# A change to a kernel

A Trainium2 kernel in raw Bass. Each change is traced through the code before it is run; then its result is given, and at the end why.

## The inputs

From the reference program:

~~~python
kernel_name = 'mk_recurrent_d2_jaxref_r8_cf61c7'
~~~

The reference program's inputs, by name, type and shape:

~~~text
L0_attn_x: float32 [1, 1024, 512]
L0_attn_Wqk_w: float32 [128, 512]
L0_attn_Wqk_b: float32 [128]
L0_attn_Wv_w: float32 [64, 512]
L0_attn_Wv_b: float32 [64]
L0_attn_Wo_w: float32 [512, 64]
L0_attn_Wo_b: float32 [512]
L0_ffn_W_base: float32 [512, 512]
L0_ffn_b_base: float32 [512]
L0_ffn_W_router: float32 [8, 512]
L0_ffn_A: float32 [8, 16, 512]
L0_ffn_B: float32 [8, 512, 16]
L1_attn_Wq: float32 [4096, 512]
L1_attn_Wk: float32 [1024, 512]
L1_attn_Wv: float32 [1024, 512]
L1_attn_Wo: float32 [512, 4096]
L1_attn_q_norm_w: float32 [128]
L1_attn_k_norm_w: float32 [128]
L1_ffn_w_up_codes: int32 [704512]
L1_ffn_w_up_absmax: float32 [11008]
L1_ffn_b_up: float32 [1376]
L1_ffn_w_up_lora_a: float32 [512, 16]
L1_ffn_w_up_lora_b: float32 [16, 1376]
L1_ffn_w_down_codes: int32 [704512]
L1_ffn_w_down_absmax: float32 [11008]
L1_ffn_b_down: float32 [512]
L1_ffn_w_down_lora_a: float32 [1376, 16]
L1_ffn_w_down_lora_b: float32 [16, 512]
~~~

## The kernel

This version passes the check below. Parts that the changes do not touch are left out, as marked.

~~~python
import math
import numpy as np
import concourse.bass as bass
from concourse import mybir
from contextlib import ExitStack
F32 = mybir.dt.float32
F32R = mybir.dt.float32r
I32 = mybir.dt.int32
ALU = mybir.AluOpType
ACT = mybir.ActivationFunctionType
AX = mybir.AxisListType
P = 128
TOK, D = 1024, 512
# ... lines 14 to 16 left out
HKV, GRP, HD = 8, 4, 128
# ... lines 18 to 72 left out
DELTA_AT = {0: (3,), 1: (4,), 2: (5,), 3: (6,), 4: (7,), 5: (8,), 6: (9, 10)}
# ... lines 74 to 98 left out
def couples(x):
# ... lines 100 to 102 left out
    if x < 7:
        even = k - 1 if k <= 2 else k
        odd = k if k <= 4 else k + 1
        return ("MM", 1, 2 * even), ("MM", 1, 2 * odd + 1), {2: ("MM", 1, 4), 4: ("MM", 1, 11)}.get(x)
# ... lines 107 to 118 left out
def unit_items(x):
    pre, post = FILL.get(x, ([], []))
    first, second, extra = couples(x) if x <= 23 else (None, None, None)
    seq = [("ST", 0)] + ([first] if first else []) + ([("PV", x - 1)] if x else [])
    seq += pre + [("ST", 1)] + ([second] if second else []) + ([("XB", 0)] if x == 0 else [])
    if x in (7, 15, 23):
        return seq + [("SH", x // NT + 1)] + post + head_items(x - EARLY_X)
    return seq + post + head_items(x - EARLY_X) + ([extra] if extra else [])
M_AT = {("SH", 0): 0}
_k = 1
for _i in [i for x in range(NBX) for i in unit_items(x)]:
    if _i[0] in ("MM", "SH", "OS", "OH", "XT"):
        M_AT[_i] = _k
        _k += 2 if _i[0] == "MM" else 1
M_END = _k
H_AT = {}
for _i in sorted((i for i in M_AT if i[0] in ("OH", "XT")), key=M_AT.get):
    H_AT[_i] = len(H_AT)
STEPS = NT * HKV
LOOP = 2 * NT
LOOPS = STEPS // LOOP
ORDER = (0, 7, 1, 6, 2, 5, 3, 4)
def block_of(n):
    return ORDER[n % NT]
def slot_items(n):
    j = n % NT
    nk = block_of(n) + 1
    s1, s2, kv = n + 1 < STEPS, n + 2 < STEPS, n + NT < STEPS
    seq = []
    def put(*names, when=True):
        if when:
            seq.extend(names)
    def keys(*kbs):
        put(*[("T", kb) for kb in kbs if kb < nk])
    def weights(kind, *ks):
        put(*[("CH", kind, k) for k in ks], when={"K": j == 0 < n and kv, "W": j == 1, "Q": j == 5 and kv}[kind])
    def ffn(at, *what):
        put(*what, when=n == at)
    def head(a, *what):
        put(*[(x, a) for x in what], when=s1)
# ... lines 159 to 172 stand in the diff
    put("KS", when=kv)
    put("IV", when=s2)
    head(2, "S")
    if j % 2 == 0:
        head(1, "EX", "NR")
        keys(1)
# ... lines 179 to 185 stand in the diff
        put("DA")
        ffn(STEPS - 2, ("FV", 0))
        ffn(STEPS - 4, ("FA", 2), ("FA", 3), ("FZ", 1))
        keys(2, 3)
    else:
        keys(1)
        ffn(STEPS - 1, ("FU", 1))
        head(1, "EX", "NR")
        head(3, "S")
        keys(2)
        ffn(STEPS - 1, ("FV", 1))
        weights("W", 2)
        head(2, "EX", "NR")
        keys(3)
        weights("W", 3)
        weights("Q", 2, 3)
# ... lines 202 to 216 stand in the diff
T_LN0, T_OUT = 0, 24
TAIL = [("KV", 0), ("OS", 4), ("KV", 1), ("VL", 0), ("OH", 4), ("OS", 5), ("KV", 2), ("VL", 1), ("WO", 4),
        ("OH", 5), ("OS", 6), ("KV", 3), ("SC", 0), ("LS", 4), ("WO", 5), ("OH", 6), ("OS", 7), ("VL", 2),
        ("SC", 1), ("KT", 0), ("LA", 4), ("LS", 5), ("WO", 6), ("OH", 7), ("SC", 2), ("KT", 1), ("XT", 4),
        ("LA", 5), ("LS", 6), ("WO", 7), ("PQ", 0), ("VL", 3), ("SC", 3), ("KT", 2), ("XT", 5), ("LA", 6),
        ("LS", 7), ("KV", 4), ("KT", 3), ("XT", 6), ("VL", 4), ("SQ", 0), ("LA", 7), ("KV", 5), ("SC", 4),
        ("QT", 0), ("XT", 7), ("VL", 5), ("KT", 4), ("KV", 6), ("SC", 5), ("PQ", 1), ("KT", 5), ("KV", 7),
        ("VL", 6), ("SC", 6), ("KT", 6), ("S0", 0), ("VL", 7), ("SC", 7), ("KT", 7), ("SQ", 1), ("QT", 1)]
KV_FREE = {}
for _x in TAIL:
    if _x[0] in ("VL", "SC"):
        KV_FREE[_x] = len(KV_FREE)
def kv_bank(b):
    return b % 2, b % 4 // 2 * 512
T_AT = {}
for _x in TAIL:
    if _x[0] in ("OS", "OH", "XT", "KT", "QT"):
        T_AT[_x] = T_OUT + len(T_AT)
T_BASE = T_OUT + len(T_AT)
S_PRO = 16
S_BASE = S_PRO + 4
W_BASE = len(W_AT)
PV_BASE = UNITS * NT
OT_BASE = 0
EX_PRO = 0
EX_BASE = EX_PRO + 4
C_PRO = {("K", 0, 0): 0, ("K", 0, 1): 1, ("Q", 0, 0): 2, ("Q", 0, 1): 3, ("Q", 0, 2): 4, ("Q", 0, 3): 5,
         ("K", 1, 0): 6, ("K", 1, 1): 7}
def _tables():
    t, s, w, pv = T_BASE, S_BASE, W_BASE, PV_BASE
    c = len(C_PRO)
    sq = 8
    at = {}
    for k in range(4):
        at[-3, ("CH", "Q", k)] = C_PRO["Q", 0, k]
    for k in range(2):
        at[0, ("CH", "K", k)] = C_PRO["K", 1, k]
    for n in range(STEPS):
        for x in slot_items(n):
# ... lines 256 to 258 left out
            elif x == "QK":
                at[n, "QT"] = t
                t += 1
                if n + NT < STEPS:
# ... lines 263 to 270 left out
            elif x == "PQ":
                at[n, x] = w
                w += 1
                sq += 4 + (n + NT < STEPS)
# ... lines 275 to 281 left out
AT, T_LAST, S_END, W_END, PV_END, NCHUNK = _tables()
T_UP1, T_LAST = T_LAST, T_LAST + 1
def up_at(u):
    return AT[STEPS - 1, "UP"] if u == 0 else T_UP1 if u == 1 else T_UP1 + u
# ... lines 286 to 306 left out
class Tally:
# ... lines 308 to 314 left out
    def link(self, ins):
        self.done(ins)
        self.settle()
def slots(eng, slot):
    for n in range(STEPS):
        slot(0, n)
def program(nc, x, w0, w1, codes, absmax, lora, consts, rows, rel, out):
    with ExitStack() as ctx:
# ... lines 323 to 330 left out
        G = sb("G", [P, NT * D])
# ... lines 332 to 339 left out
        DQ = sb("DQ", [P, 4, DQN])
# ... lines 341 to 379 left out
        CODES = DQ[:, 0, :].bitcast(I32)
# ... lines 381 to 385 left out
        T = [ctx.enter_context(nc.psum_tensor(f"T{k}", [P, 512], F32)) for k in range(2)]
# ... lines 387 to 466 left out
        stack_high = sem("stack_high")
# ... lines 468 to 514 left out
        def _(sp):
# ... lines 516 to 584 left out
            def load_tile(j):
                if j >= 4:
                    sp.wait_ge(fw_split, j - 3)
                sp.dma_start(STAGE[j % 4], wd_dram[:, j * 1024:(j + 1) * 1024]).then_inc(in_fw[j % 4], 16)
            def load_codes(chunk):
                if chunk:
                    sp.wait_ge(dq_selected, chunk)
                else:
                    sp.wait_ge(w_free, W_AT["WO", NT - 1] + 1)
                sp.dma_start(CODES, codes[chunk * P:(chunk + 1) * P, :]).then_inc(in_codes, 16)
            def load_absmax(chunk):
                sp.wait_ge(dq_selected, chunk + 1)
                sp.dma_start(DQ[:, 3, :], absmax[chunk * P:(chunk + 1) * P, :]).then_inc(in_absmax, 16)
            def slot(g, i):
# ... lines 599 to 603 left out
                if jj == 1 and i > 1:
                    load_absmax(i // 4 - 1)
                if known == 0 and isinstance(g, int):
                    w1_first("K", 1, 0)
                    w1_first("K", 1, 1)
                if j == 1:
                    w1_next("W", g, i, 2)
                    w1_next("W", g, i, 3)
                if not isinstance(g, int) or known < STEPS - NT:
                    if j == 2:
                        w1_next("Q", g, i + 3, 0)
                        w1_next("Q", g, i + 3, 1)
                    if j == 5:
                        w1_next("Q", g, i, 2)
                        w1_next("Q", g, i, 3)
                if (not isinstance(g, int) or known < STEPS - 2 * NT) and j == 6:
                    w1_next("K", g, i + 2, 0)
                    w1_next("K", g, i + 2, 1)
                if j == 0:
                    w1_next("W", g, i + 1, 0)
                    w1_next("W", g, i + 1, 1)
                if jj == 1 and i > 1:
                    load_codes(i // 4)
                    sp.wait_ge(dq_scaled, i // 4 + 1)
                    sp.dma_start(wd_dram[:, bass.ds((i // 4 - 1) * DQN, DQN)], DQ[:, 1, :]).then_inc(out_dq, 16)
                if known == STEPS - 6:
                    sp.wait_ge(lora_zero, 2)
                    copies3(columns(0, KT), lora[:, L_LA:L_LA + 512].rearrange("p (k n) -> p k n", k=KT)[:, :, 0:RANK1])
                    copies3(columns(KT * STACK, FT),
                            lora[:, L_DLA:L_DLA + FT * P].rearrange("p (k n) -> p k n", k=FT)[:, :, 0:RANK1])
                    copies3(lambda c: VSF[c:c + RANK1, :], lora[0:RANK1, L_DLB:L_DLB + D])
                if known == STEPS - 4:
                    sp.wait_ge(lora_zero, 3)
                    copies3(lambda c: RAWF[c:c + RANK1, 0:FT * P], lora[0:RANK1, L_LB:L_LB + FT * P])
                if known == STEPS - 3:
                    sp.wait_ge(stack_low, 2)
                    sp.wait_ge(out_dq, 16 * (4 * 1024 // DQN + 2))
                    load_tile(0)
                if known == STEPS - 1:
                    sp.wait_ge(s_free, S_END - S_PRO)
                    load_tile(1)
                    sp.wait_ge(t_full, AT[STEPS - 2, "last"] + 1)
                    load_tile(2)
                    load_tile(3)
                if i == STEPS - 1:
                    load_absmax(i // 4)
            slots(sp, slot)
            sp.wait_ge(t_full, AT[STEPS - 1, "last"] + 1)
# ... lines 652 to 669 stand in the diff
                tt = t % 4
                sp.wait_ge(out_done, t + 1)
                sp.dma_start(out[t * P:(t + 1) * P, :], PBF[:, (8 + tt) * D:(9 + tt) * D]).then_inc(out_y[tt], 16)
                if t == 3:
                    for u in range(4, NT):
                        sp.wait_ge(out_y[u - 4], 16)
                        sp.dma_start(PBF[:, (4 + u) * D:(5 + u) * D], x1_dram[u * P:(u + 1) * P, :])\
                            .then_inc(in_x1[u - 4], 16)
            for tt in range(4):
                sp.wait_ge(out_y[tt], 32)
        @block.gpsimd
        def _(pool):
            e = nc.gpsimd
            ch = Tally(pool, p_chain, p_passed)
            def low_half(q, hi, lo, n, np_=P):
                hold(pool, w_high, q + 1, p_passed)
                e.tensor_tensor(r(lo, n, np_), RAW[0:np_, q % 2, 0:n], rf(hi, n, np_), ALU.subtract).then_inc(split, 1)
            def rstd(t, bias=False):
                k = t % 2
                hold(pool, var_ready, t + 1, p_passed)
                ch.link(e.tensor_scalar(VE[:, k:k + 1], MV[:, k, 1:2], 1.0, LN_EPS, ALU.mult, ALU.add))
                root = e.tensor_tensor(RSTD[:, k:k + 1], VE[:, k:k + 1], C[:, C_EXP:C_EXP + 1], ALU.pow)
                if bias:
                    ch.link(root)
                    ch.link(e.tensor_tensor(NB[:, k:k + 1], MV[:, k, 0:1], RSTD[:, k:k + 1], ALU.mult))
                    root = e.tensor_scalar(NB[:, k:k + 1], NB[:, k:k + 1], -1.0, 0.0, ALU.mult, ALU.add)
                root.then_inc(rstd_ready, 1)
            def divide(m, a, L, count, scale):
                k = m % 2 * 4 + a
                hold(pool, exp_done, count, p_passed)
                ch.link(e.tensor_tensor(RI[:, k:k + 1], SM[:, k:k + 1], C[:, C_EXP + 5:C_EXP + 6], ALU.pow))
                e.tensor_scalar(pb(m, a, 0, L), pb(m, a, 0, L), RI[:, k:k + 1], scale,
                                ALU.mult, ALU.mult).then_inc(probs_ready, 1)
            def inverse_rms(g, m, count, n):
                k = m % 2
                hold(pool, squares, count, p_passed)
                ch.link(e.tensor_scalar(SQB[:, k, 0:n], SQ[:, k, 0:n], 1.0 / HD, RMS_EPS, ALU.mult, ALU.add))
                ch.link(e.tensor_tensor(SQC[:, k, 0:n], SQB[:, k, 0:n], C[:, C_EXP:C_EXP + n], ALU.pow))
                e.tensor_tensor(INV[:, k, 0:n], SQC[:, k, 0:n], C[:, bass.ds(g * 5 + C_ISL, n)], ALU.mult)\
                    .then_inc(inv_ready, 1)
            def inverse_k(b):
                hold(pool, squares0, b + 1, p_passed)
                ch.link(e.tensor_scalar(SQK[:, 1, b:b + 1], SQK[:, 0, b:b + 1], 1.0 / HD, RMS_EPS, ALU.mult, ALU.add))
# ... lines 713 to 734 left out
            ch.link(e.tensor_tensor(c1, c1, tri, ALU.mult))
            ch.link(e.tensor_tensor(CMP[:, 0, :], CMP[:, 0, :], CMP[:, 1, :], ALU.add))
            w = CMP[:, 0, :].rearrange("p (n j) -> p n j", j=NEXP)
            h4, h2 = (CMP[:, 1, 0:256].rearrange("p (n j) -> p n j", j=4), CMP[:, 1, 256:384].rearrange("p (n j) -> p n j", j=2))
            ch.link(e.tensor_tensor(h4, w[:, :, 0:4], w[:, :, 4:8], ALU.add))
            ch.link(e.tensor_tensor(h2, h4[:, :, 0:2], h4[:, :, 2:4], ALU.add))
# ... lines 741 to 747 left out
            def shift0(u):
# ... lines 749 to 752 left out
                ch.link(e.tensor_copy(hi, MX[:, :]))
                hi = hi.bitcast(F32).rearrange("p (b h) -> p b h", b=4)
                ch.link(e.tensor_copy(rows_[:, :, :, 24], hi))
# ... lines 756 to 761 left out
            def gate0(t):
                hold(pool, y_tanh, t + 1, p_passed)
                g = G[:, t * D:(t + 1) * D]
                ch.link(e.tensor_tensor(TMP[t % 2], TMP[t % 2], g, ALU.mult))
# ... lines 766 to 806 left out
            def slot(g, i):
# ... lines 808 to 810 left out
                for it in slot_items(known):
                    if it == "V":
# ... lines 813 to 817 left out
                        ch.link(e.tensor_copy(kv(group, vh, P), KVS[:, k, HD:2 * HD]))
# ... lines 819 to 823 left out
                    elif it == "DD" and i % 4 == 1 and i > 1:
                        hold(pool, in_absmax, i // 4 * 16, p_passed)
                        e.tensor_tensor(DQ[:, 1, :], DQ[:, 1, :], DQ[:, 3, :], ALU.mult).then_inc(dq_scaled, 1)
                    elif it == "IV":
                        n = 5 if known + NT < STEPS else 4
# ... lines 829 to 857 left out
        def _(act):
# ... lines 859 to 1016 left out
            def lines(g, i, part):
                jj = i % 4
                todo = {(1, 0): (0, 1), (1, 1): (2,), (2, 0): (4, 3), (2, 1): (5,), (3, 0): (6,), (3, 1): (7,)}
                for ln in todo.get((jj, part), ()):
                    chunk = g * 4 + i // 4
                    to = {0: 1, 4: 2}.get(ln, 3)
                    if ln == 0:
                        act.wait_ge(in_codes, (chunk + 1) * 16)
                        act.wait_ge(out_dq, chunk * 16 + 16)
                    if ln > 1 and to == 3:
                        act.wait_ge(line_used, chunk * 6 + {2: 1, 3: 2, 5: 3, 6: 4, 7: 5}[ln])
                    if ln == 1:
                        act.wait_ge(dq_scaled, chunk + 1)
                    sc, bi = LINES[ln]
                    e.activation(DQ[:, to, :], CODES, ACT.Copy, scale=sc, bias=bi).then_inc(line, 1)
            def slot(g, i):
# ... lines 1033 to 1035 left out
                for it in slot_items(known):
                    if it[0] == "T":
                        kb = it[1]
                        c = at(g, i, ("PV", kb))
                        act.wait_ge(t_full, at(g, i, it) + 1)
                        act.wait_ge(pv_done, c - 2)
                        e.activation(r(PT + AT[i, ("PV", kb)] % 3 * 1024, 512), T[AT[known, it] % 2][:, :],
                                     ACT.Copy).then_inc(t_act, 1)
                    elif it[0] == "EX":
                        exp1(i + 1, it[1], L, at(g, i, ("S", it[1])) + (1 - S_PRO))
                    elif it == "PQ":
                        sum_squares(i + 2, w_full, at(g, i, "PQ") + 1, WB)
                    elif it == "WO":
                        act.wait_ge(t_act, at(g, i, "WO"))
                        act.sem_inc(t_act, 1)
                    elif it == "PKV":
                        if known == 0:
                            act.wait_ge(out_x1[3], 16)
                        copy_kv(i + 2, at(g, i, "PKV") + 1, T[AT[known, "PKV"] % 2])
                    elif it == "KS":
                        squares_k(i + 2, at(g, i, "PKV") + 1)
                    elif it == "QN":
                        if known + NT < STEPS:
                            scale_k(i + 2, n0 + 3, at(g, i - 1, "KT") + 1 if known else T_BASE)
                    elif it == "QK":
                        high_q(i + 2, at(g, i, "QT") + 1, T[AT[known, "QT"] % 2])
                        if (known, "KT") in AT:
                            high_k(i // NT + 1, i % NT, at(g, i, "KT") + 1, T[AT[known, "KT"] % 2])
                    elif it == "E":
                        act.wait_ge(pv_done, at(g, i, ("PV", block_of(i))) + 1)
                        e.activation(r(OT + i % 2 * 1024, 512), VB[:, :], ACT.Copy).then_inc(ot_high, 1)
                    elif it[0] == "CH":
                        kind, c = it[1], it[2]
                        if c == 0 and kind == "K":
                            act.wait_ge(t_full, at(g, i - 1, "PKV") + 1)
                        elif c == 0 and kind == "W":
                            act.wait_ge(t_full, at(g, i - 1, "WO") + 1)
                        act.wait_ge(in_raw[(QL1 + AT[known, it]) % 2], raw_count(g, i, it))
                        e.activation(w1_view(kind, c, W_H), raw_view(kind, QL1 + AT[known, it]), ACT.Copy).then_inc(w_high, 1)
                    elif it[0] == "FA":
                        x = it[1]
# ... lines 1077 to 1085 stand in the diff
                    elif it == "UP":
                        relu(0)
                    elif it == "DA":
# ... lines 1089 to 1096 stand in the diff
            def relu(u):
                k, j = up_at(u), u % FT
                act.wait_ge(t_full, k + 1)
                if u >= 2:
                    act.wait_ge(t_free, up_at(u - 2) + 1)
                if u == FT - 1:
                    act.wait_ge(pad_set, 1)
                e.activation(PBF[:, 2048 + u % 2 * 512:2560 + u % 2 * 512], T[k % 2][:, :], ACT.Relu,
                             bias=C[:, C_BUP + j:C_BUP + j + 1]).then_inc(t_act, 1)
            def tanh1(u):
                act.wait_ge(d_full, u + 1)
                if u >= 4:
                    act.wait_ge(y_scaled, u - 3)
                e.activation(DQ[:, u % 4, 0:D], y_psum(u), ACT.Tanh, scale=0.5).then_inc(y_tanh, 1)
            slots(act, slot)
            relu(1)
# ... lines 1113 to 1126 stand in the diff
        def _(dve):
            e = nc.vector
            ch = Tally(dve, v_chain, v_passed)
            def stats(t, src):
                k = t % 2
                ch.link(e.bn_stats(ST[:, k, :], src))
                e.bn_aggr(MV[:, k, :], ST[:, k, :]).then_inc(var_ready, 1)
            def apply(t, src, slot_):
                k = t % 2
                dve.wait_ge(var_ready, t + 1)
                dve.wait_ge(rstd_ready, t + 1)
                e.tensor_scalar(slot_, src, MV[:, k, 0:1], RSTD[:, k:k + 1], ALU.subtract, ALU.mult)\
                    .then_inc(xn_ready, 1)
            def low_xt(k, t):
                dve.wait_ge(t_act, k + 1)
                e.tensor_tensor(XT[:, 1, :, t * P:(t + 1) * P], T[k % 2][:, :].rearrange("p (k n) -> p k n", k=KT),
                                XT[:, 0, :, t * P:(t + 1) * P].bitcast(F32), ALU.subtract).then_inc(t_free, 1)
            dve.wait_ge(in_const, 16)
            ch.done(e.tensor_scalar(QKW[:, 0:1], C[:, C_QKW:C_QKW + 1], 1.0 / math.sqrt(HD), None, ALU.mult))
            e.memset(CMP[:, 0, 0:8], 0.0).then_inc(dq_scaled, 1)
            ch.done(e.tensor_copy(QKW[:, 1:2], C[:, C_QKW + 1:C_QKW + 2]))
            ch.done(e.tensor_scalar(SLC[:, :], C[:, C_SLOPE:C_SLOPE + 4], -1.0, None, ALU.mult))
            lq, lk = C[:, C_MASK + 1:C_MASK + 2], C[:, C_MASK + 3:C_MASK + 4]
            ch.link(e.tensor_tensor(MS[:, 0:1], lq, lk, ALU.mult))
            ch.done(e.tensor_tensor(MS[:, 1:2], C[:, C_MASK:C_MASK + 1], MS[:, 0:1], ALU.add))
            ch.done(e.tensor_tensor(MS[:, 2:3], lq, MS[:, 0:1], ALU.subtract))
            ch.done(e.tensor_tensor(MS[:, 3:4], C[:, C_MASK + 2:C_MASK + 3], MS[:, 0:1], ALU.add))
            e.tensor_tensor(MS[:, 4:5], lk, MS[:, 0:1], ALU.subtract).then_inc(masks_ready, 1)
            ch.settle()
            dve.wait_ge(masks_ready, 1)
            for blk in range(4):
                b = C[:, C_BQK + blk:C_BQK + blk + 1]
                if blk < 2:
                    e.tensor_tensor(BQ[:, blk:blk + 1], b, MS[:, 2:3], ALU.mult).then_inc(masks_ready, 1)
                else:
                    e.scalar_tensor_tensor(BQ[:, blk:blk + 1], b, MS[:, 4:5], MS[:, 0:1], ALU.mult, ALU.add)\
                        .then_inc(masks_ready, 1)
            ch.done(e.memset(SHF, 0.0))
# ... lines 1165 to 1251 left out
            ch.link(e.tensor_copy(hi, MX[:, :]))
# ... lines 1253 to 1278 left out
            def normalise(t, k, full, free):
                dve.wait_ge(full, k + 1)
                sums = T[k % 2][:, 0:256].rearrange("p (h e) -> p h e", h=H0)
                ch.link(e.reciprocal(RS[:, t % 2, :], sums[:, :, E0]))
# ... lines 1283 to 1393 left out
                    normalise(t, T_AT[x], t_full, t_free)
                elif kind == "OH":
                    dve.wait_ge(t_act, T_AT[x] + 1)
                    low_on(t, T_AT[x], t_free)
                elif kind == "WO":
                    gated_output(t)
                elif kind == "LS":
                    stats_x1(t)
                elif kind == "XT":
                    low_xt(T_AT[x], t)
                elif kind == "VL":
                    low_v0(t)
                elif kind == "SC":
                    scale0(t)
                elif kind == "KT":
                    low_k(0, t, T_AT[x] + 1, T[T_AT[x] % 2])
                elif kind == "SQ":
                    if t == 0:
                        dve.wait_ge(out_x1[2], 16)
                    scale_q0(t)
                elif kind == "QT":
                    low_q(t, T_AT[x] + 1, T[T_AT[x] % 2])
                elif kind == "S0":
                    for k in range(4):
                        dve.wait_ge(out_x1[k], 32)
                    dve.wait_ge(out_dq, 16)
                    for a in range(4):
                        bias_max(0, a, P, S_PRO + a + 1, S[a % 2])
            dve.wait_ge(kv_free, 2 * NT)
            dve.sem_inc(v_split, NT)
            def combine(i, part):
                jj, chunk = i % 4, i // 4
                ln = {(1, 0): 1, (2, 1): 2, (2, 0): 3, (3, 1): 5, (3, 0): 6}.get((jj, part))
                if ln:
                    use_line(chunk, ln)
                if (jj, part) == (0, 1) and chunk:
                    use_line(chunk - 1, 7)
# ... lines 1431 to 1440 stand in the diff
                if ln not in (1, 5):
                    dve.wait_ge(line_used, chunk * 6 + {2: 1, 3: 2, 6: 4, 7: 5}[ln])
                e.tensor_tensor(DQ[:, b, :], DQ[:, b, :], DQ[:, 3, :], op).then_inc(line_used, 1)
            def select(chunk):
                hold(dve, line_used, chunk * 6 + 6, v_passed)
                e.copy_predicated(DQ[:, 1, :], CODES, DQ[:, 2, :]).then_inc(dq_selected, 1)
                dve.wait_ge(dq_selected, chunk + 1)
            def slot(g, i):
                known = LOOP * g + i if isinstance(g, int) else i
                n0 = g * LOOP + i
                L = block_of(i + 1) * P + P
                for it in slot_items(known):
                    if it[0] == "S":
                        a = it[1]
                        if i % NT == NT - 1 and a == 0:
                            ch.link(e.tensor_scalar(SLC[:, :], C[:, bass.ds(g * 8 + (C_SLOPE + (i // NT + 1) * 4), 4)],
                                                    -1.0, None, ALU.mult))
                        if a == 0 and i > 0:
                            prev = (at(g, i - 1, "last") + 1) if i >= 1 else None
                            dve.wait_ge(t_full, prev)
                        bias_max(i + 1, a, L, at(g, i, it) + 1, S[AT[known, it] % 2])
                    elif it[0] == "T":
                        low_pt(at(g, i, it) + 1, None, T[AT[known, it] % 2], AT[i, ("PV", it[1])])
                    elif it == "WO":
                        dve.wait_ge(t_full, at(g, i, "WO") + 1)
                        t = block_of(i - 1)
                        dve.wait_ge(t_free, at(g, i, "WO"))
                        y, part = G[:, t * D:(t + 1) * D], T[AT[known, "WO"] % 2][:, :]
                        if known <= NT:
                            e.tensor_copy(y, part).then_inc(t_free, 1)
                        else:
                            e.tensor_tensor(y, y, part, ALU.add).then_inc(t_free, 1)
                    elif it == "PKV":
                        dve.wait_ge(t_act, at(g, i, "PKV") + 1)
                        dve.wait_ge(t_free, at(g, i, "PKV"))
                        dve.sem_inc(t_free, 1)
                    elif it == "QN":
                        dve.wait_ge(t_full, at(g, i - 1, "QT") + 1 if known else T_BASE)
                        scale_q(i + 2, n0 + 3)
                    elif it == "QK":
                        low_q(i + 2, at(g, i, "QT") + 1, T[AT[known, "QT"] % 2])
                        if (known, "KT") in AT:
                            low_k(i // NT + 1, i % NT, at(g, i, "KT") + 1, T[AT[known, "KT"] % 2])
                    elif it == "E":
                        o = OT + i % 2 * 1024
                        dve.wait_ge(ot_high, n0 + 1 + OT_BASE)
                        e.tensor_tensor(r(o + 512, 512), VB[:, :], rf(o, 512), ALU.subtract).then_inc(ot_low, 1)
                    elif it[0] == "CH":
                        kind, c = it[1], it[2]
                        dve.wait_ge(w_high, at(g, i, it) + (QL1 + 1))
                        e.tensor_tensor(w1_view(kind, c, W_L), raw_view(kind, QL1 + AT[known, it]),
                                        w1_view(kind, c, W_H).bitcast(F32), ALU.subtract).then_inc(split, 1)
                    elif it[0] == "FA":
                        x, k = it[1], AT[known, it]
                        dst, n = (AU, 512) if x == 0 else (AD + (x - 1) * 512, min(512, FT * P - (x - 1) * 512))
# ... lines 1496 to 1505 stand in the diff
                        add_delta(it[1], 0)
                    elif it[0] == "FV":
                        add_delta(it[1], 1)
                    elif it == "UP":
# ... lines 1510 to 1517 stand in the diff
                dve.wait_ge(delta_full, 2 * j + down + 1)
                dve.wait_ge(in_fw[j % 4], 16 * (j // 4 + 1))
                half = STAGE[j % 4][:, down * 512:down * 512 + 512]
                e.tensor_tensor(half, half, delta_bank(j, down)[:, :], ALU.add).then_inc(delta_added, 1)
            def split_up(u):
                k, o = up_at(u), X2 + u % 2 * 1024
                src = PBF[:, 2048 + u % 2 * 512:2560 + u % 2 * 512]
                dve.wait_ge(t_act, k + 1)
                if u - 2 == FT - 1:
                    dve.wait_ge(d_full, 4)
                elif u >= 2:
                    dve.wait_ge(x2_ready, down_count(u - 2))
                ch.link(e.tensor_copy(r(o, 512), src))
                e.tensor_tensor(r(o + 512, 512), src, rf(o, 512), ALU.subtract).then_inc(t_free, 1)
            def gate1(u):
                dve.wait_ge(y_tanh, NT + u + 1)
                y = DQ[:, u % 4, 0:D]
                e.scalar_tensor_tensor(y, y, 1.0, y_psum(u), ALU.add, ALU.mult).then_inc(y_ready, 1)
            def result(u):
                dve.wait_ge(y_ready, NT + u + 1)
                g = G[:, u * D:(u + 1) * D]
# ... lines 1539 to 1554 stand in the diff
                    for tt in range(4):
# ... lines 1556 to 1561 stand in the diff
            for u in range(4, 8):
                gate1(u)
                result(u)
        @block.tensor
        def _(pe):
            e = nc.tensor
            def mm3(dst, lh, ll, rh, rl, start, stop):
                e.matmul(dst, lh, rh, start=start, stop=False)
                e.matmul(dst, lh, rl, start=False, stop=False)
                return e.matmul(dst, ll, rh, start=False, stop=stop)
            def xt(half, kt, a, n):
                return XT[:, half, kt, a:a + n]
            def ring(k):
                if isinstance(k, int) and k < 2:
                    return
                pe.wait_ge(t_free, k - 1)
            def transpose_x(k, t, count):
                ring(k)
                turn_x(k, XN[t % 4], count, t_full)
            def turn_x(k, xn, count, full):
                pe.wait_ge(xn_ready, count)
                for kt in range(KT):
                    last = e.transpose(T[k % 2][:, kt * P:(kt + 1) * P], xn[:, kt * P:(kt + 1) * P], IDENT)
                last.then_inc(full, 1)
            pe.wait_ge(in_const, 16)
            for t in range(NT):
                transpose_x(T_LN0 + t, t, t + 1)
            def qk(blk, nt):
                k = T_A["QK", blk, nt]
                ring(k)
                for kt in range(KT):
                    c = kt * 512 + blk * P
                    last = mm3(T[k % 2][:, :], r(WQK_H + c, P), r(WQK_L + c, P), xt(0, kt, nt * 512, 512),
                               xt(1, kt, nt * 512, 512), kt == 0, kt == KT - 1)
                last.then_inc(t_full, 1)
            def var(t):
                k = T_A["VAR", t]
                ring(k)
# ... lines 1600 to 1768 left out
            def project_q(row, wait_w, chunk, bank=WB, full=w_full):
                if wait_w is not None:
                    pe.wait_ge(w_free, wait_w)
                for kt in range(KT):
                    pe.wait_ge(split, chunk(kt) + (QL1 + 1))
# ... lines 1774 to 1777 left out
            def project_kv(row, k, bank, chunk, full=t_full):
                if k is not None:
                    ring(k)
                pe.wait_ge(split, chunk + (QL1 + 1))
# ... lines 1782 to 1870 left out
            def slot(g, i):
# ... lines 1872 to 1874 left out
                for it in slot_items(known):
# ... lines 1876 to 1921 left out
                    elif it[0] == "FU":
                        delta_up(it[1])
                    elif it[0] == "FV":
                        delta_down(it[1])
# ... lines 1926 to 1928 left out
                    elif it == "E":
                        if known == STEPS - 2:
                            values1(g, i, block_of(i) - 1)
                        values1(g, i, block_of(i))
            def delta_up(j):
                if j == 0:
                    pe.wait_ge(w_free, W_END)
                    pe.wait_ge(stack_low, 2)
                    pe.wait_ge(t_free, AT[STEPS - 4, ("FA", 3)] + 1)
                else:
                    pe.wait_ge(delta_added, 2 * j - (0 if j <= 2 else 1))
                for kt in range(KT):
                    last = e.matmul(WB[:, kt * P:(kt + 1) * P], r(AU + kt * P, P, STACK), r(BU + j * P, P, STACK),
                                    start=True, stop=True)
                last.then_inc(delta_full, 1)
            def delta_down(j):
                if j == 2:
                    pe.wait_ge(ot_low, STEPS + OT_BASE)
                else:
                    pe.wait_ge(delta_added, 2 * j + 1 if j < 2 else 2 * j)
                e.matmul(delta_bank(j, 1)[:, :], r(AD + j * P, P, STACK), r(BD, D, STACK), start=True, stop=True)\
                    .then_inc(delta_full, 1)
            def up(u):
                k, tg, j = up_at(u), u // FT, u % FT
                if tg == 0:
                    pe.wait_ge(fw_split, j + 1)
                ring(k)
                for kt in range(KT):
                    last = mm3(T[k % 2][:, :], up_weights(0, j, kt), up_weights(1, j, kt), xt(0, kt, tg * 512, 512),
                               xt(1, kt, tg * 512, 512), kt == 0, kt == KT - 1)
                last.then_inc(t_full, 1)
            def down(u):
                tg, j, o = u // FT, u % FT, X2 + u % 2 * 1024
                pe.wait_ge(t_free, up_at(u) + 1)
                if u == 0:
                    pe.wait_ge(s_free, S_END - S_PRO)
                for tt in range(4):
                    if tg and j == 0:
                        if tt == 0:
                            pe.wait_ge(delta_added, 2 * FT)
                        if tt == 2:
                            pe.wait_ge(y_ready, NT + 2)
                    last = mm3(y_psum(tg * 4 + tt), r(o + tt * P, P), r(o + 512 + tt * P, P), down_weights(0, j),
                               down_weights(1, j), j == 0, j == FT - 1)
                    if j == FT - 1:
                        last.then_inc(d_full, 1)
                if j < FT - 1:
                    last.then_inc(x2_ready, 1)
            slots(pe, slot)
            delta_up(2)
            up(1)
# ... lines 1980 to 1989 stand in the diff
    import concourse.bacc as bacc
    from concourse.bass_utils import run_bass_kernel_spmd
    a = {k: np.asarray(v) for k, v in inputs.items()}
    def tiles(w):
        k = w.shape[0] // P
        return w.reshape(k, P, -1).transpose(1, 0, 2).reshape(P, -1)
    qk = a["L0_attn_Wqk_w"].reshape(H0, E0, 2, D)
    bqk = a["L0_attn_Wqk_b"].reshape(H0, E0, 2)
    stacked, bias = [], []
    for w in range(2):
        q = np.broadcast_to(qk[:, None, :, w, :], (H0, 4, E0, D)).reshape(2 * P, D)
        stacked.append(q)
        bias.append(np.broadcast_to(bqk[:, None, :, w], (H0, 4, E0)).reshape(2, P))
    w_qk = np.concatenate(stacked).T
    w_var = np.concatenate([a["L0_attn_Wv_w"], a["L0_ffn_A"].reshape(NEXP * RANK0, D), a["L0_ffn_W_router"]])
    w_var = np.pad(w_var, ((0, NVAR - len(w_var)), (0, 0))).T
    w_exp = a["L0_ffn_B"].transpose(0, 2, 1).reshape(P, D)
    w_o = np.broadcast_to(a["L0_attn_Wo_w"].T.reshape(H0, 1, E0, D), (H0, 2, E0, D)).reshape(P, D)
    w0 = np.concatenate([tiles(w_qk), tiles(w_var), tiles(a["L0_ffn_W_base"].T), w_exp, w_o], 1)
    wq = a["L1_attn_Wq"].reshape(HKV, GRP * HD, D)
    wk = a["L1_attn_Wk"].reshape(HKV, HD, D)
    wv = a["L1_attn_Wv"].reshape(HKV, HD, D)
    wo = a["L1_attn_Wo"].T.reshape(HKV, GRP * HD, D)
    w1 = np.concatenate([np.concatenate([tiles(np.concatenate([wq[g], wk[g], wv[g]]).T), tiles(wo[g])], 1)
                         for g in range(HKV)])
    pad = FT * P - FF
    def ff_layout(up, down):
        up = np.pad(up.reshape(FF, D), ((0, pad), (0, 0))).reshape(FT, P, KT, P).transpose(3, 0, 2, 1)
        down = np.pad(down.reshape(D, FF), ((0, 0), (0, pad))).reshape(D, FT, P).transpose(2, 1, 0)
        both = np.concatenate([up.reshape(P, FT, D), down], 2).reshape(P, NDQ, DQN)
        return both.transpose(1, 0, 2).reshape(NDQ * P, DQN)
    codes = ff_layout(a["L1_ffn_w_up_codes"], a["L1_ffn_w_down_codes"])
    absmax = ff_layout(np.repeat(a["L1_ffn_w_up_absmax"], 64), np.repeat(a["L1_ffn_w_down_absmax"], 64))
    def wide(w):
        return np.pad(w, ((0, 0), (0, P - w.shape[1])))
    def tall(w):
        return np.pad(w, ((0, P - w.shape[0]), (0, 0)))
# ... lines 2027 to 2059 left out
~~~

## The check

Each version is built for the chip and then run in the instruction-level simulator with its race detector on. The run must end, and the outputs must be finite and agree with the reference within bounds. A version can fail by a data race, a semaphore race, a deadlock, NaN or inf, wrong values, a read of memory that it has not written, or a refusal by the build. The simulator fills memory that was never written with NaN and refuses most reads of bytes that still belong to an earlier tile.

## Change 1, to the kernel above

~~~diff
--- before.py
+++ after.py
@@ -159,14 +159,16 @@
     ffn(STEPS - 6, ("FZ", 0))
     put("V", when=0 < n <= STEPS - NT)
     weights("K", 0, 1)
-    put("DC", "DB", when=n > 0)
+    put("DC", "DB", when=0 < n < STEPS - 1)
+    ffn(STEPS - 3, ("FB", 0))
     put("PQ", when=s2)
     head(0, "S")
     head(1, "S")
+    ffn(STEPS - 3, ("FB", 1))
     weights("W", 0, 1)
     weights("Q", 0, 1)
     head(0, "EX")
-    put("DD", when=j % 2 == 1)
+    put("DD", when=j % 2 == 1 and n < STEPS - 1)
     put("PKV", when=kv)
     head(0, "NR")
     keys(0)
@@ -179,7 +181,7 @@
         head(3, "S")
         head(2, "EX", "NR")
         put("QN", when=s2)
-        put("DD")
+        put("DD", when=n != STEPS - 4)
         ffn(STEPS - 2, ("FU", 0))
         put("WO", when=n > 0)
         head(3, "EX", "NR")
@@ -202,15 +204,14 @@
         head(3, "EX", "NR")
         put("QN", when=s2)
         put("WO")
-        put("DA")
+        put("DA", when=n < STEPS - 1)
         ffn(STEPS - 5, ("FA", 0), ("FA", 1))
-        ffn(STEPS - 3, "FB")
         keys(4, 5, 6, 7)
     put("QK", when=s2)
+    put("DD", when=n == STEPS - 4)
     ffn(STEPS - 2, ("FH", 0))
     ffn(STEPS - 1, ("FH", 1), "UP")
     put("E")
-    put("DZ", when=n == STEPS - 1)
     ffn(STEPS - 2, ("FL", 0))
     ffn(STEPS - 1, ("FL", 1))
     return seq
@@ -652,18 +653,14 @@
             for tt in range(4):
                 sp.dma_start(PBF[:, (8 + tt) * D:(9 + tt) * D], x1_dram[tt * P:(tt + 1) * P, :]).then_inc(in_x1[tt], 16)
             sp.wait_ge(out_dq, 16 * NDQ)
-            for j in (4, 5):
+            for j in range(4, 10):
                 load_tile(j)
             sp.wait_ge(dq_scaled, NDQ + 1)
             sp.dma_start(wd_dram[:, (NDQ - 1) * DQN:NDQ * DQN], DQ[:, 1, :]).then_inc(out_dq, 16)
-            for j in (6, 7):
-                load_tile(j)
             sp.wait_ge(out_dq, 16 * (NDQ + 1))
             row = (FT - 1) * 1024 + 512
             sp.dma_start(wd_dram[FF % P:FF % P + 1, row:row + D], lora[RANK1:RANK1 + 1, L_DLB:L_DLB + D])\
                 .then_inc(out_dq, 16)
-            for j in (8, 9):
-                load_tile(j)
             sp.wait_ge(out_dq, 16 * (NDQ + 2))
             load_tile(10)
             for t in range(NT):
@@ -1077,9 +1074,10 @@
                         act.wait_ge(t_full, AT[known, it] + 1)
                         dst, n = (AU, 512) if x == 0 else (AD + (x - 1) * 512, min(512, FT * P - (x - 1) * 512))
                         e.activation(r(dst, n, STACK), T[AT[known, it] % 2][0:STACK, 0:n], ACT.Copy).then_inc(t_act, 1)
-                    elif it == "FB":
+                    elif it == ("FB", 0):
                         act.wait_ge(in_lora, 16 * 12)
                         e.activation(r(BU, FT * P, STACK), RAWF[0:STACK, 0:FT * P], ACT.Copy).then_inc(stack_high, 1)
+                    elif it == ("FB", 1):
                         e.activation(r(BD, D, STACK), VSF[0:STACK, :], ACT.Copy).then_inc(stack_high, 1)
                     elif it[0] == "FH":
                         high_tile(it[1])
@@ -1089,8 +1087,6 @@
                         lines(g, i, 0)
                     elif it == "DB":
                         lines(g, i - 1, 1)
-                    elif it == "DZ":
-                        lines(g, i, 1)
             def high_tile(j):
                 act.wait_ge(delta_added, 2 * max(j, FT - 1 if j == FT - 2 else 0) + 2)
                 e.activation(tile(FW_HI[j]), STAGE[j % 4], ACT.Copy).then_inc(fw_high, 1)
@@ -1113,14 +1109,19 @@
             act.wait_ge(t_act, T_LAST)
             act.sem_inc(t_act, 1)
             high_tile(2)
+            lines(0, STEPS - 2, 1)
             for u in range(2 * FT):
-                for j in DELTA_AT.get(u, ()):
+                for j in DELTA_AT.get(u, ())[:1]:
                     high_tile(j)
                 if u == FT - 1:
                     for tt in range(4):
                         tanh1(tt)
                 if u + 2 < 2 * FT:
                     relu(u + 2)
+                for j in DELTA_AT.get(u, ())[1:]:
+                    high_tile(j)
+                if u < 2:
+                    lines(0, STEPS - 1, u)
             for tt in range(4, NT):
                 tanh1(tt)
         @block.vector
@@ -1431,10 +1432,6 @@
                     ch.link(e.tensor_scalar(CODES, CODES, 8, None, ALU.bitwise_and))
                 if (jj, part) == (0, 0) and chunk:
                     select(chunk - 1)
-                if (i, part) == (STEPS - 1, 0):
-                    use_line(chunk, 7)
-                    ch.link(e.tensor_scalar(CODES, CODES, 8, None, ALU.bitwise_and))
-                    select(chunk)
             def use_line(chunk, ln):
                 dve.wait_ge(line, chunk * 8 + (5 if ln == 3 else ln + 1))
                 b, op = (1, ALU.min) if ln < 4 else (2, ALU.max)
@@ -1496,10 +1493,12 @@
                         dve.wait_ge(t_act, k + 1)
                         e.tensor_tensor(R[64:STACK, dst:dst + n], T[k % 2][64:STACK, 0:n],
                                         R[64:STACK, dst:dst + n].bitcast(F32), ALU.subtract).then_inc(t_free, 1)
-                    elif it == "FB":
-                        dve.wait_ge(stack_high, 2)
+                    elif it == ("FB", 0):
+                        dve.wait_ge(stack_high, 1)
                         e.tensor_tensor(R[32:64, BU:BU + FT * P], RAWF[32:64, 0:FT * P],
                                         R[32:64, BU:BU + FT * P].bitcast(F32), ALU.subtract).then_inc(stack_low, 1)
+                    elif it == ("FB", 1):
+                        dve.wait_ge(stack_high, 2)
                         e.tensor_tensor(R[32:64, BD:BD + D], VSF[32:64, :], R[32:64, BD:BD + D].bitcast(F32),
                                         ALU.subtract).then_inc(stack_low, 1)
                     elif it[0] == "FU":
@@ -1510,8 +1509,6 @@
                         split_up(0)
                     elif it == "DC":
                         combine(i - 1, 0)
-                    elif it == "DZ":
-                        combine(i, 0)
                     elif it == "DD":
                         combine(i, 1)
             def add_delta(j, down):
@@ -1539,16 +1536,17 @@
                 e.scalar_tensor_tensor(g, DQ[:, u % 4, 0:D], 0.5, g, ALU.mult, ALU.mult).then_inc(y_scaled, 1)
             slots(dve, slot)
             add_delta(2, 0)
+            add_delta(2, 1)
             split_up(1)
-            add_delta(2, 1)
             dve.wait_ge(t_full, T_LAST + 1)
             dve.wait_ge(t_free, T_LAST)
             e.tensor_tensor(G[:, 4 * D:5 * D], G[:, 4 * D:5 * D], T[T_LAST % 2][:, :], ALU.add).then_inc(t_free, 1)
+            combine(STEPS - 2, 0)
             for u in range(2 * FT):
                 for j in DELTA_AT.get(u, ()):
                     add_delta(j, 0)
                     add_delta(j, 1)
-                if u == 0:
+                if u == 3:
                     dve.wait_ge(in_absmax, NDQ * 16)
                     e.tensor_tensor(DQ[:, 1, :], DQ[:, 1, :], DQ[:, 3, :], ALU.mult).then_inc(dq_scaled, 1)
                 if u == FT - 1:
@@ -1556,6 +1554,12 @@
                         gate1(tt)
                 if u + 2 < 2 * FT:
                     split_up(u + 2)
+                if u < 2:
+                    combine(STEPS - 1, 1 - u)
+                if u == 2:
+                    use_line(STEPS // 4 - 1, 7)
+                    ch.link(e.tensor_scalar(CODES, CODES, 8, None, ALU.bitwise_and))
+                    select(STEPS // 4 - 1)
                 if u in (FT - 1, FT):
                     for tt in (0, 1) if u == FT - 1 else (2, 3):
                         result(tt)
@@ -1980,10 +1984,13 @@
             delta_down(2)
             output1(0, STEPS, STEPS + OT_BASE, T_LAST, T[T_LAST % 2])
             for u in range(2 * FT):
-                for j in DELTA_AT.get(u, ()):
+                for j in DELTA_AT.get(u, ())[:1]:
                     delta_up(j)
                     delta_down(j)
                 down(u)
+                for j in DELTA_AT.get(u, ())[1:]:
+                    delta_up(j)
+                    delta_down(j)
                 if u + 2 < 2 * FT:
                     up(u + 2)
 def kernel(**inputs):
~~~

### Trace

1. Diff, hunk by hunk.
   - `slot_items`: the DC, DB, DA, DD and DZ items disappear from slot 63. DD of slot 60 moves behind "QK". "FB" splits into ("FB", 0) and ("FB", 1) and moves earlier in slot 61. Touches DQ lines, BU, BD.
   - SP tail: tiles 4 to 9 load in one run, before the last `wd_dram` chunk write. Touches STAGE, `fw_split`, `in_fw`, `out_dq`.
   - ACT: FB split, DZ branch gone; `lines(0, 62, 1)` goes after `high_tile(2)`, `lines(0, 63, u)` into u = 0 and 1; second deltas come after the relu.
   - DVE: last-chunk combine leaves `combine`; FB split with `stack_high` 1 and 2; `add_delta(2, 1)` before `split_up(1)`; `combine(62, 0)` before the loop; `combine(63, 1 - u)` at u = 0, 1; line 7, mask and `select(15)` at u = 2; the `in_absmax` multiply at u = 3.
   - PE: the second delta of a step moves behind `down(u)`.

2. Sizes. `STEPS` = 8*8 = 64. Chunks are `i // 4`, 0 to 15, and DELTA_AT ends at tile 10, so FT = 11. The printed bounds fit NDQ = 16, and 11*1024/16 gives DQN = 704; `4 * 1024 // DQN + 2` = 7 agrees with that.

3. FB. Does ("FB", 0) on DVE see its operand? ACT does `act.wait_ge(in_lora, 16 * 12)`, copies to BU, increments `stack_high` to 1; DVE waits 1, subtracts, increments `stack_low`. ("FB", 1) uses 2. `delta_up(0)` and `load_tile(0)` wait `stack_low` 2, so both halves are covered. Whether BU or BD aliases something still live at the new place in slot 61 rests on addresses that are left out.

4. The line order for chunk 15, by hand. ACT makes 0 and 1 after slot 61, 2, 4 and 3 in slot 62, and before the change 5, 6, 7 through slot 63. `DC` of slot 62 gives `combine(61, 0)`, for which line is None, and DD of slot 62 gives `combine(62, 1)`: line 2. After the slots `combine(62, 0)` uses line 3, u = 0 `combine(63, 1)` uses line 5, u = 1 `combine(63, 0)` uses line 6, u = 2 uses line 7. ACT's line 5 waits `line_used` 90 + 3 = 93, line 6 waits 94, line 7 waits 95. Those are the counts after lines 3, 5 and 6 are used. The order is consistent, with `line` reaching 15*8 + 8 = 128.

5. Does the moved DD of slot 60 break chunk 14? `combine(60, 1)` is (0, 1), so `use_line(14, 7)`; DC of slot 61 gives `combine(60, 0)`, mask and `select(14)`. Line 7 still precedes the select, which also holds for `line_used` 14*6 + 6 = 90. Closed.

6. Tiles 6 to 9 before the last chunk write. Tile 9 ends at column 10240; chunk 15 starts at 15*704 = 10560. `sp.wait_ge(out_dq, 16 * NDQ)` = 256; as `lines` waits `chunk * 16 + 16` before chunk 0, one increment predates the chunks, so 256 means chunk 14 landed. The data for tiles 4 to 9 exists. `load_tile(9)` waits `fw_split` 6, tile 5, handled at u = 2; nothing there needs the last chunk.

7. Who waits for `select(15)`? In the unchanged SP slot: `if i == STEPS - 1: load_absmax(i // 4)`, and `load_absmax(15)` opens with `sp.wait_ge(dq_selected, chunk + 1)`, that is 16. `select` is the printed incrementer, one per chunk; its own `dve.wait_ge(dq_selected, chunk + 1)` fits a start at 0. After the slots `dq_selected` is 15 (`select(14)` in slot 61). Formerly DZ in slot 63 supplied 16; now only u = 2 of DVE's loop does.

8. What is behind that SP wait? SP has one instruction stream, so the waits on it block all that follows. Before it in slot 63 stand `load_tile(1)`, `load_tile(2)`, `load_tile(3)`; after it stand the `out_dq` wait and `for j in range(4, 10): load_tile(j)`. So with SP held at `dq_selected` 16, tiles 0 to 3 are loaded, and `in_fw[0]` is 16.

9. Can DVE reach u = 2? Trip u = 0: DELTA_AT[0] = (3,), `add_delta(3, ·)` waits `in_fw[3]` at 16*(3//4 + 1) = 16, supplied by tile 3. Then `split_up(2)` and `combine(63, 1)`. Trip u = 1: DELTA_AT[1] = (4,), `add_delta(4, 0)` runs at the top of the trip and waits `in_fw[4 % 4]` = `in_fw[0]` at 16*(4//4 + 1) = 32. That second 16 comes from `load_tile(4)`, which is behind `load_absmax(15)`. `select(15)` is at the bottom of trip u = 2, behind this wait.

10. Is the cycle closed by another supplier? `load_tile` is SP's function, and its printed calls load each tile once; the target `16 * (j // 4 + 1)` counts exactly one load per tile. `in_fw[0]` cannot reach 32 through tiles 1 to 3, which use `in_fw[1]` to `in_fw[3]`. SP waits for DVE's `select(15)`, DVE waits for SP's tile 4. The removed DZ carried the select that SP's unchanged wait depends on.

11. Remaining places. PE's moved second delta concerns only u = 6 with (9, 10): `down(6)` uses tile 6, already split earlier, and deltas 10 follow it on all engines. `add_delta(2, 1)` before `split_up(1)` needs `delta_down(2)`, issued by PE before `up(1)` work matters. The u = 3 multiply would wait `in_absmax` 256, also behind SP's stuck wait.

12. Weighing. The SP/DVE cycle of steps 7 to 10 is met on every schedule, with each link on a printed line. The aliasing in slot 61 of step 3 is only an open possibility and no printed line shows it failing. The forecast is that SP stops at `dq_selected` 16 and DVE at `in_fw[0]` 32, and the run does not end.

Verdict before the run: it deadlocks (chance of passing: 4 in 100).

### Result

The version deadlocked.

~~~text
DeadlockException: Deadlock detected!
simulate(): machine quiescent with 48 timeline(s) still parked — deadlock:
  core 0 I-18452: parked on SemWait { wait: SyncWait { sync_type: semaphore, id: 197, ant_name: Some("delta_added"), wait_mode: sem_ge_imm, wait_value: Some(9), wait_reg: None }, receive_overhead_ns: 29 }
  core 0 I-18
~~~

## Trying a fix

Steps 7 to 10 found it. The message, cut after its first wait, shows `delta_added` at 9: PE's `delta_up(5)`, 2*5 - 1, awaiting `add_delta(4, 0)`, which step 9 holds. The repair must issue `load_absmax(15)` behind tiles 4 to 9, whose data needs no `select(15)`.

~~~diff
--- before.py
+++ after.py
@@ -647,6 +647,4 @@
                     load_tile(2)
                     load_tile(3)
-                if i == STEPS - 1:
-                    load_absmax(i // 4)
             slots(sp, slot)
             sp.wait_ge(t_full, AT[STEPS - 1, "last"] + 1)
@@ -656,4 +654,5 @@
             for j in range(4, 10):
                 load_tile(j)
+            load_absmax(NDQ - 1)
             sp.wait_ge(dq_scaled, NDQ + 1)
             sp.dma_start(wd_dram[:, (NDQ - 1) * DQN:NDQ * DQN], DQ[:, 1, :]).then_inc(out_dq, 16)
~~~

Tiles 4 and 5 now arrive without `select(15)`, so DVE reaches u = 2 and selects. Tile 9 asks only `fw_split` 6, from tiles up to 5, and DVE's `in_absmax` wait at u = 3 stands behind tile 6 alone, so no new cycle shows. `NDQ - 1` is 15, as before. What remains is the left-out aliasing of BU and BD in slot 61, and the left-out order of the split engine; both look likely to hold. Chance of passing: 82 in 100.

The patched version passed the check.

The run confirms the cycle is gone and no second fault shows in the simulator; the patched version was not run on a chip. It cures the fault. It gives up the early issue of the last absmax load, which now also stands behind `load_tile(9)` and its `fw_split` 6. The repair did not have to go that far: `select(15)` at u = 2 needs no tile after 5, so a place behind tiles 4 and 5 would break this cycle too. The forecast left the aliasing of BU and BD, and the split engine's order, to left-out lines. The run proves no hunk alone.

## Why change 1 failed

A wait in one engine's stream holds all that the stream issues after it. A moved increment must therefore not depend on anything that the other engine issues behind its wait for that increment. Before the change, `DZ` ran `select(15)` in slot 63, ahead of DVE's loop and so of its first wait for tile 4. A chip would hang too; the Trainium skill lists unsatisfiable semaphore waits as a cause of hangs.

The trace in hindsight. The trace's verdict was right, and steps 7 to 10 decided it.

Step 4 has two false statements. "`combine(61, 0)`, for which line is None": the table holds `(1, 0): 1`, so it uses line 1, and the 93 counted there needs lines 1, 2 and 3. "ACT makes 0 and 1 after slot 61": `DA` of slot 61 calls `lines(g, i, 0)` in that slot. Neither touches the verdict. Step 5 puts the mask in `combine(60, 0)`. It stands beside `use_line(chunk - 1, 7)` in the (0, 1) branch, so `combine(60, 1)` runs it, and `select(14)` still follows. Step 11's "issued by PE before `up(1)` work matters" does not match PE's stream, which runs `delta_up(2)`, `up(1)`, `delta_down(2)`; the patched version keeps that order and passed.

Step 3 left the BU and BD aliasing to left-out lines; the patched version keeps that code, and the check found no fault there. Step 11's stuck `in_absmax` wait followed from the same cycle and is freed by the patch.

To carry over. When a change moves an increment later on one engine, find every wait on that semaphore in the other engines' streams, unchanged lines included, and check whether what stands behind such a wait is needed before the moved increment.
